# A change to a kernel

A Trainium2 kernel in raw Bass for eight cores. Each change is traced through the code before it is run; then its result is given, and at the end why.

## The inputs

From the reference program:

~~~python
kernel_name = 'mk_adj_resnorm_d2_adj_r2_e01957'
_drawn_inputs = setup_inputs
def setup_inputs(seed: int=0):
    np.random.seed(seed)
    _w = jnp.asarray
    def _rec_inputs():
        import jax
        import jax.numpy as jnp
        _gk = jax.random.key(seed)
        x = -0.0002928 + 1 * jax.random.normal(jax.random.fold_in(_gk, 1), (2048, 512), jnp.float32)
        _a = jax.random.bernoulli(jax.random.fold_in(_gk, 2), 0.000976562, (2048, 2048))
        _a = jnp.logical_or(_a, jnp.swapaxes(_a, -1, -2))
        _a = jnp.logical_or(_a, jnp.eye(2048, dtype=bool))
        _af = _a.astype(jnp.float32)
        adj = _af
        return (x, adj)
    x, adj = _rec_inputs()
    def _L0_gnn_setup():
        import jax, jax.numpy as jnp
        import numpy as np
        N = 2048
        D_IN = 512
        H = 16
        DH = D_IN // H
        ALPHA = 0.2
        MASK_VAL = -65500.0
        key = jax.random.key(seed)
        ks = jax.random.split(key, 7)
        x = jax.random.normal(ks[0], (N, D_IN), dtype=jnp.float32)
        adj = jax.random.randint(ks[1], (N, N), 0, 2).astype(jnp.float32)
        s = 1.0 / np.sqrt(D_IN)
        W_seq = jax.random.normal(ks[2], (D_IN, D_IN), dtype=jnp.float32) * s
        a1 = jax.random.normal(ks[3], (DH,), dtype=jnp.float32) / np.sqrt(DH)
        a2 = jax.random.normal(ks[4], (DH,), dtype=jnp.float32) / np.sqrt(DH)
        W_out = jax.random.normal(ks[5], (D_IN, D_IN), dtype=jnp.float32) * s
        b_out = jax.random.normal(ks[6], (D_IN,), dtype=jnp.float32) * 0.01
        return {'x': x, 'adj': adj, 'W_seq': W_seq, 'a1': a1, 'a2': a2, 'W_out': W_out, 'b_out': b_out}
    _L0_gnn_all = _L0_gnn_setup()
    _L0_gnn_in = {k: v for k, v in _L0_gnn_all.items() if k in ('W_seq', 'a1', 'a2', 'W_out', 'b_out')}
    del _L0_gnn_all
    def _L1_gnn_setup():
        import jax, jax.numpy as jnp
        import numpy as np
        N = 4096
        IN_FEATURES = 512
        OUT_FEATURES = 512
        key = jax.random.key(seed)
        k_x, k_adj, k_w, k_b = jax.random.split(key, 4)
        x = jax.random.normal(k_x, (N, IN_FEATURES), dtype=jnp.float32)
        adj = jax.random.uniform(k_adj, (N, N), dtype=jnp.float32)
        stdv = 1.0 / np.sqrt(OUT_FEATURES)
        weight = jax.random.uniform(k_w, (IN_FEATURES, OUT_FEATURES), dtype=jnp.float32, minval=-stdv, maxval=stdv)
        bias = jax.random.uniform(k_b, (OUT_FEATURES,), dtype=jnp.float32, minval=-stdv, maxval=stdv)
        return {'x': x, 'adj': adj, 'weight': weight, 'bias': bias}
    _L1_gnn_all = _L1_gnn_setup()
    _L1_gnn_in = {k: v for k, v in _L1_gnn_all.items() if k in ('weight', 'bias')}
    del _L1_gnn_all
    return {'x': x, 'adj': adj, 'L0_gnn_W_seq': _L0_gnn_in['W_seq'], 'L0_gnn_a1': _L0_gnn_in['a1'], 'L0_gnn_a2': _L0_gnn_in['a2'], 'L0_gnn_W_out': _L0_gnn_in['W_out'], 'L0_gnn_b_out': _L0_gnn_in['b_out'], 'L1_gnn_weight': _L1_gnn_in['weight'], 'L1_gnn_bias': _L1_gnn_in['bias']}
def setup_inputs(seed=0):
    import zlib
    import numpy as np
    out = dict(_drawn_inputs(seed))
    spreads = {}
    factors = {'L0_gnn_b_out': 3.896, 'L1_gnn_bias': 3.878}
    for name, (base, spread) in spreads.items():
        noise = np.random.default_rng([zlib.crc32(name.encode()), seed]).standard_normal(out[name].shape)
        drawn = base * np.exp(spread * noise) if base else spread * noise
        out[name] = jnp.asarray(drawn.astype(out[name].dtype))
    for name, factor in factors.items():
        out[name] = (out[name] * factor).astype(out[name].dtype)
    return out
~~~

## The kernel

This version passes the check below. Parts that the changes do not touch are left out, as marked.

~~~python
import numpy as np
import concourse.bass as bass
from concourse import mybir
from contextlib import ExitStack
P = 128
N = 2048
D = 512
H = 16
DH = D // H
T = N // P
KC = D // P
CORES = 8
OWN = N // CORES
OT = OWN // P
HALVES = 2
OTHER = T - OT
NR = 1024
RT = NR // P
LISTED = NR - OWN
K = 8
LONG_K = K - 1
# ... lines 22 to 28 stand in the diff
RSTD_AT = 4
HELPED = (SETS - 2, SETS - 1)
HELP = 3
AHEAD = 6
# ... lines 33 to 39 stand in the diff
CV = 2 * C
CW = 2 * CV
CH = 4
NCH = T // CH
BANK = 512
TB = BANK // CW
AG = [(0, 6), (6, 11), (11, 16)]
SLOPE = 0.2
STEEP = 2.0 ** 40
UP = 64.0
FP8_ONE = 56
BY_GPSIMD = [f"edges_in{u}" for u in range(ROWS)] + ["al_in"]
# ... lines 52 to 56 left out
fp8, u8, u32, i32 = mybir.dt.float8e4, mybir.dt.uint8, mybir.dt.uint32, mybir.dt.int32
# ... lines 58 to 65 left out
    def sb(self, name, shape, dt):
        return self.ctx.enter_context(self.nc.sbuf_tensor(name, shape, dt))
    def pb(self, name, shape, dt):
        return self.ctx.enter_context(self.nc.psum_tensor(name, shape, dt))
    def sem(self, name):
        if (self.stage, name) not in self.sems:
            taken = self.again.pop() if self.again else self.nc.alloc_semaphore(f"{self.stage}_{name}")
            self.sems[self.stage, name] = taken
        return self.sems[self.stage, name]
# ... lines 75 to 81 left out
        self.idb = r.sb("idb", [P, P], fp16)
        self.w16 = [[r.sb(f"w_{m}{w}", [P, KC, D], fp16) for w in ("h", "l")] for m in ("out", "gcn")]
        self.bias = r.sb("bias", [P, 2, D], fp32)
        self.x1 = r.sb("x1_own", [P, OT, D], fp32)
        self.g16 = [r.sb(f"edge_sums_{w}", [P, KC, OWN], fp16) for w in ("h", "l")]
class Lists:
    def __init__(self, nc, ctx, io):
        r = Room(nc, ctx, "lists", io)
        self.edges = r.sb("edge_nodes", [P, SETS, K], u32)
# ... lines 91 to 97 stand in the diff
        self.from_own = r.sb("from_own", [P, RT, OWN], fp16)
        self.long_row = r.sb("long_row", [P, RT, P], fp16)
        self.s1 = r.sb("s1", [P, SETS, H], fp32)
        self.xr = r.sb("xr", [P, RT, D], fp32)
        self.x_own_in = r.sem("x_own_in")
# ... lines 103 to 122 stand in the diff
        prod = sb("prod", [P, KC, 2, D], fp32)
        junk = prod[:, 0].rearrange("p a n -> p (a n)").bitcast(fp16)
        wp16 = [sb(f"w{w}", [P, KC, WX], fp16) for w in ("h", "l")]
        av = sb("av", [P, 2, DH], fp32)
        wa = sb("wa", [P, KC, 2 * H], fp32)
        al = prod[:, 2:4].rearrange("p k a n -> p (k a n)").rearrange("p (t i) -> p t i", t=RT)
        own16 = sb("own16", [P, OT, N], fp16)
        w2f = (own16[:].rearrange("p t n -> p (t n)").bitcast(fp32).rearrange("p (k n) -> p k n", k=KC), wf[:])
        picks = sb("picks", [P, OTHER, RC], fp8)
# ... lines 132 to 136 left out
        ids = sb("ids", [P, OTHER, 2], fp16)
        before = sb("before", [P, P], fp16)
        one_each = sb("one_each", [P, OTHER], fp32)
        flag = sb("flag", [P, OTHER], fp32)
        flag16 = sb("flag16", [P, OTHER + 1], fp16)
        sofar = sb("sofar", [P, OTHER + 1], fp16)
        far = sb("far", [P, OTHER], fp32)
        rank = sb("rank", [P, OTHER], fp32)
        idx_own = sb("idx_own", [P, RT], u32)
# ... lines 146 to 152 stand in the diff
        long_far = sb("long_far", [P, RT], fp32)
        long_rank = sb("long_rank", [P, RT], fp32)
        long_picks = sb("long_picks", [P, RT, P], fp16)
        long_data = sb("long_data", [P, RT, 2], fp16)
        psq = [pb(f"psq{u}", [P, D], fp32) for u in range(2)]
        psc = [pb(f"psc{u}", [P, 2 * H], fp32) for u in range(2)]
        small = pb("small", [P, BANK], fp32)
        plong = pb("plong", [P, RT, P], fp16)
        counts = small[:, 0:OTHER + 1]
# ... lines 162 to 164 left out
        long_at = small[:, 80:82]
# ... lines 166 to 169 left out
        edges_in = [sem(f"edges_in{u}") for u in range(ROWS)]
# ... lines 171 to 173 left out
        filled = sem("filled")
        consts_ready = sem("consts_ready")
# ... lines 176 to 186 left out
        scored = sem("scored")
        tile_scored = sem("tile_scored")
        tile_in = [sem(f"tile_in{u}") for u in range(STAGED)]
        seen_counted = sem("seen_counted")
        flag_step = sem("flag_step")
        counted = sem("counted")
        picked = sem("picked")
        listing = sem("listing")
        idx_step = sem("idx_step")
# ... lines 196 to 204 stand in the diff
        long_listed = sem("long_listed")
        long_turned = sem("long_turned")
        block = ctx.enter_context(nc.Block())
        @block.sync
        def _(sp):
            def load_x(b):
                if b == 2:
                    sp.wait_ge(x_split, 2)
                sp.dma_start(xs[b], io["x_t"].rearrange("(k p) n -> p k n", p=P)[:, :, b * CB:(b + 1) * CB]
# ... lines 214 to 220 left out
            for t in range(OT):
                sp.dma_start(rows[t], io["adj"][t * P:(t + 1) * P, :]).then_inc(own_edges_in[t], 16)
# ... lines 223 to 227 left out
            for m, name in enumerate(("b_out", "b_gcn")):
# ... lines 229 to 239 left out
                                 ).then_inc(own_al_in, 16)
                sp.wait_ge(tile_staged, t + 1)
                sp.wait_ge(tile_scored, t + 1)
                sp.dma_start(table[:, t, :], staged[t % STAGED]).then_inc(tile_in[t % STAGED], 16)
            for u in range(STAGED):
                sp.wait_ge(tile_in[u], 16 * len(range(u, T, STAGED)))
            sp.wait_ge(bias_loaded, 32)
        @block.gpsimd
        def _(pool):
# ... lines 249 to 257 stand in the diff
                           allow_small_or_imprecise_dtypes=True).then_inc(consts_ready, 1)
            nc.gpsimd.iota(ranks[:], pattern=[[1, RC]], base=0, channel_multiplier=0,
                           allow_small_or_imprecise_dtypes=True).then_inc(consts_ready, 1)
# ... lines 261 to 267 stand in the diff
            pool.wait_ge(a_loaded, 32)
            pool.wait_ge(w_loaded, 16)
            for k in range(KC):
                for a in range(2):
# ... lines 272 to 308 stand in the diff
                nc.gpsimd.indirect_dma_start(lists.xr[:, t, :], None, io["x_rows"],
                                             bass.IndirectOffsetOnAxis(ap=idx[:, t:t + 1], axis=0)
                                             ).then_inc(lists.x_listed_in, 16)
        @block.scalar
        def _(act):
            def x_cut(b):
                act.wait_ge(x_loaded[b], 16)
                if b >= 2:
                    act.wait_ge(projected, BLOCK * (b - 1))
                    act.wait_ge(scored, BLOCK * (b - 1))
                for c in np.split(np.arange(CB), 2 if b == 0 else 1):
                    at = slice(c[0], c[-1] + 1)
                    nc.scalar.activation(xp[0][:, :, b % 2, at], xs[b][:, :, at], ACT.Copy).then_inc(x_high, 1)
# ... lines 322 to 334 left out
            def count(t):
                if t < OT:
                    act.wait_ge(own_edges_in[t], 16)
                else:
                    act.wait_ge(edges_in[t % ROWS], 16 * ((t - OT) // ROWS + 1))
# ... lines 340 to 342 left out
                nc.scalar.activation(own16[:, t] if t < OT else junk, rows[t % ROWS], ACT.Copy,
# ... lines 344 to 387 left out
        def _(dve):
            def x_low(b):
                for j, c in enumerate(np.split(np.arange(CB), 2 if b == 0 else 1)):
                    at = slice(c[0], c[-1] + 1)
                    dve.wait_ge(x_high, b + 2 if b else j + 1)
                    nc.vector.tensor_tensor(xp[1][:, :, b % 2, at], xs[b][:, :, at], xp[0][:, :, b % 2, at],
                                            ALU.subtract).then_inc(x_split, 1)
            def w2_low(m):
                dve.wait_ge(w2_high[m], 1)
                nc.vector.scalar_tensor_tensor(kept.w16[m][1][:], w2f[m], UP, kept.w16[m][0][:], ALU.mult, ALU.subtract)
            def wa_sum(k):
# ... lines 399 to 429 stand in the diff
            nc.vector.tensor_scalar(far[:], flag[:], -NEVER, NEVER, ALU.mult, ALU.add).then_inc(flag_step, 1)
            dve.wait_ge(counted, 1)
            dve.wait_ge(flag_step, 4)
            nc.vector.tensor_tensor(rank[:], counts[:, 0:OTHER], far[:], ALU.add).then_inc(flag_step, 1)
            nc.vector.tensor_scalar(lists.verdict[:, 0:1], counts[:, OTHER:OTHER + 1], float(LISTED), None, ALU.is_gt)
            dve.wait_ge(consts_ready, 3)
            dve.wait_ge(flag_step, 5)
            for t in range(OTHER):
                nc.vector.tensor_scalar(picks[:, t, :], ranks[:], rank[:, t:t + 1], None, ALU.is_equal,
# ... lines 439 to 442 left out
            nc.vector.tensor_copy(idx[:, OT:RT], listed_at[:, :, 0]).then_inc(idx_ready, 1)
            nc.vector.tensor_scalar(pad[:, OT:RT], listed_at[:, :, 1], -float(N), float(N), ALU.mult,
                                    ALU.add).then_inc(idx_step, 1)
            nc.vector.tensor_scalar(lists.idx_s1[:, OT:RT], listed_at[:, :, 0], float(TABLE // H), None, ALU.mult)
            nc.vector.tensor_copy(listed[:, OT:RT], listed_at[:, :, 1]).then_inc(idx_step, 1)
            nc.vector.tensor_copy(long_data[:, OT:RT, 0], listed_at[:, :, 0]).then_inc(idx_step, 1)
            dve.wait_ge(idx_step, 1)
            nc.vector.tensor_tensor(idx_own[:, OT:RT], listed_at[:, :, 0], pad[:, OT:RT], ALU.add).then_inc(idx_ready, 1)
            for k in range(1, KC):
                wa_sum(k)
            dve.wait_ge(wa_high, 1)
# ... lines 454 to 477 stand in the diff
                                           ALU.mult).then_inc(long_step, 1)
            dve.wait_ge(long_step, 2)
            nc.vector.tensor_copy(long16[:, 0:RT], is_long[:]).then_inc(long_step, 1)
            nc.vector.tensor_tensor_scan(long_sofar[:, 1:RT + 1], one_each[:, 0:RT], is_long[:], 0.0, ALU.mult,
                                         ALU.add).then_inc(long_step, 1)
            nc.vector.tensor_scalar(long_far[:], is_long[:], -NEVER, NEVER, ALU.mult, ALU.add).then_inc(long_step, 1)
            dve.wait_ge(long_counted, 1)
            dve.wait_ge(long_step, 5)
            nc.vector.tensor_tensor(long_rank[:], long_counts[:, 0:RT], long_far[:], ALU.add).then_inc(long_step, 1)
            nc.vector.tensor_scalar(lists.verdict[:, 1:2], long_counts[:, RT:RT + 1], float(P), None, ALU.is_gt)
            dve.wait_ge(long_step, 6)
            for t in range(RT):
                nc.vector.tensor_scalar(long_picks[:, t, :], ranks[:, 0:P], long_rank[:, t:t + 1], None,
                                        ALU.is_equal).then_inc(long_picked, 1)
# ... lines 492 to 498 stand in the diff
            def x_tile(x, k, t):
                return xp[x][:, k, t // BLOCK % 2, t % BLOCK * P:(t % BLOCK + 1) * P]
            def project(t):
                pe.wait_ge(x_split, t // BLOCK + 2 if t >= BLOCK // 2 else 1)
                if t >= 2:
                    pe.wait_ge(tile_staged, t - 1)
                for k in range(KC):
                    for m, (x, w) in enumerate(PARTS):
# ... lines 507 to 509 left out
            def score(t):
                if t >= 2:
                    pe.wait_ge(tile_scored, t - 1)
                for k in range(KC):
                    for m, (x, w) in enumerate(PARTS):
# ... lines 515 to 517 left out
            def count_long():
                pe.wait_ge(long_step, 5)
                nc.tensor.matmul(long_counts, before[:], long16[:], start=True, stop=False)
                nc.tensor.matmul(long_counts, lists.ones16[:], long_sofar[:], start=False, stop=True).then_inc(long_counted, 1)
            def list_long():
                pe.wait_ge(long_picked, RT)
                for t in range(RT):
                    last = nc.tensor.matmul(long_at, long_picks[:, t, :], long_data[:, t, :], start=(t == 0),
                                            stop=(t == RT - 1))
                last.then_inc(long_listed, 1)
                for t in range(RT):
                    last = nc.tensor.transpose(plong[:, t, :], long_picks[:, t, :], kept.idb[:])
# ... lines 530 to 536 stand in the diff
                    last = nc.tensor.matmul(seen[:, j:j + 1], own16[:, t, OWN + j * P:OWN + (j + 1) * P],
                                            lists.ones16[:, 0:1], start=(t == 0), stop=(t == OT - 1))
            last.then_inc(seen_counted, 1)
            pe.wait_ge(consts_ready, 5)
            pe.wait_ge(flag_step, 3)
            nc.tensor.matmul(counts, before[:], flag16[:], start=True, stop=False)
            nc.tensor.matmul(counts, lists.ones16[:], sofar[:], start=False, stop=True).then_inc(counted, 1)
            for t in range(1, BLOCK):
                project(t)
# ... lines 546 to 559 left out
                score(t)
            for t in range(2 * BLOCK, T):
                project(t)
                score(t)
            count_long()
            list_long()
def attend_lists(nc, kept, lists, io):
    with ExitStack() as ctx:
        r = Room(nc, ctx, "lists", io)
# ... lines 569 to 576 stand in the diff
        es = sb("es", [P, 2, K, H], fp32)
        el = sb("el", [P, 2, K, H], fp32)
        ed = sb("ed", [P, 2, K, H], fp32)
        ew = sb("ew", [P, 2, K, H], fp32)
        den = sb("den", [P, SETS, H], fp32)
        den16 = sb("den16", [P, 2, H], fp16)
        long_den = sb("long_den", [P, RT, H], fp32)
        part = sb("part", [P, 2, D], fp16)
        rec = sb("rec", [P, 2, 2, H], fp32)
# ... lines 586 to 599 left out
        gmx = sb("gmx", [2 * H, 1], fp32)
        grow = sb("grow", [1, 2 * H], fp32)
        x1r = sb("x1r", [P, 2, D], fp32)
        xp = sb("xp", [P, 2, 2, D], fp16)
        pacc = [pb(f"pacc{u}", [P, D], fp32) for u in range(4)]
        ph = pb("ph", [P, 2, KC, P], fp16)
        pm = pb("pm", [P, D], fp32)
        pg = [pb(f"pg{u}", [P, 2, OWN], fp32) for u in range(2)]
# ... lines 608 to 616 stand in the diff
        max_turned = sem("max_turned")
        max_row = sem("max_row")
        max_spread = sem("max_spread")
        bounded = sem("bounded")
        longer_counted = sem("longer_counted")
        judged = sem("judged")
        s1_in = [sem(f"s1_in{u}") for u in range(BUFFERS)]
        nodes_in = [sem(f"nodes_in{u}") for u in range(BUFFERS)]
        guarded = sem("guarded")
# ... lines 626 to 663 left out
        def edges_of(n):
            return LONG_K if ORDER[n] == LONG else K
# ... lines 666 to 671 left out
        def mixed_in(n):
            if n == FIRST_MIXED:
                return [t for t in range(RT) if ORDER.index(t) < n]
            return [t for t in range(RT) if ORDER.index(t) == n - 1 >= FIRST_MIXED]
# ... lines 676 to 681 left out
        def _(pool):
            def fetch(n):
                for k in range(edges_of(n)):
                    nc.gpsimd.indirect_dma_start(
                        nodes[:, n % BUFFERS, k, :], None, io["table"],
                        bass.IndirectOffsetOnAxis(ap=lists.edges[:, ORDER[n], k:k + 1], axis=0)
                    ).then_inc(nodes_in[n % BUFFERS], 16)
            def fetch_scores(n):
                if ORDER[n] >= OT:
                    nc.gpsimd.indirect_dma_start(
# ... lines 692 to 694 left out
            def rstd(t):
# ... lines 696 to 699 left out
                nc.gpsimd.tensor_tensor(ve[:, u], mv[:, u, 1:2], consts[:, 0:1], ALU.add).then_inc(rstd_step, 1)
# ... lines 701 to 705 left out
            def weigh_last(n):
                pool.wait_ge(e_ready, n + 1)
                first, at = by_dve(n), (2 * HELP - 1) * HELPED.index(n)
                for k in range(first, K):
                    v = nodes[:, n % BUFFERS, k, 2 * H:TABLE].rearrange("p (h d) -> p h d", h=H)
                    nc.gpsimd.tensor_tensor(v, v, spread(el[:, n % 2, k, :][:, :, None], [P, H, DH]),
                                            ALU.mult).then_inc(last_weighed, 1)
                for j, k in enumerate(range(first + 1, K)):
                    pool.wait_ge(last_weighed, at + HELP + j)
                    total = nodes[:, n % BUFFERS, first, 2 * H:TABLE]
                    nc.gpsimd.tensor_tensor(total, total, nodes[:, n % BUFFERS, k, 2 * H:TABLE],
                                            ALU.add).then_inc(last_weighed, 1)
            for c, value in enumerate((EPS, -0.5, -1.0)):
                nc.gpsimd.memset(consts[:, c:c + 1], value).then_inc(consts_set, 1)
            pool.wait_ge(consts_set, 3)
            nc.gpsimd.indirect_dma_start(lists.rows[LONG % ROWS], None, io["adj"],
                                         bass.IndirectOffsetOnAxis(ap=idx[:, LONG:LONG + 1], axis=0)
                                         ).then_inc(lists.long_edges_in, 16)
            for n in range(SETS + RSTD_AT + 1):
                for t in mixed_in(n - RSTD_AT):
                    rstd(t)
                if n < SETS:
                    if n >= BUFFERS:
                        pool.wait_ge(set_summed, n - BUFFERS + 1)
                    fetch_scores(n)
                    if ORDER[n] == LONG:
                        pool.wait_ge(long_found, 1)
                    fetch(n)
# ... lines 734 to 736 left out
        def _(act):
# ... lines 738 to 769 left out
            for n in SLOTS:
                if n - 1 == ORDER.index(LONG):
                    act.wait_ge(den_ready, n)
                    nc.scalar.activation(den16[:, 0], den[:, LONG], ACT.Copy).then_inc(part_high, 1)
# ... lines 774 to 799 left out
        def _(dve):
            def edge_scores(n):
# ... lines 802 to 804 left out
                nc.vector.tensor_tensor(top_s[:, s], s1[:, s], kept.G[:, H:2 * H], ALU.add).then_inc(top_ready, 1)
# ... lines 806 to 808 left out
                nc.vector.tensor_tensor(es[:, u, 0:c], nodes[:, n % BUFFERS, 0:c, H:2 * H],
                                        spread(s1[:, s:s + 1, :], [P, c, H]), ALU.add).then_inc(e_sum, 1)
# ... lines 811 to 824 left out
            def edge_weights(n):
                s, u, c = ORDER[n], n % 2, edges_of(n)
                dve.wait_ge(e_exp, n + 1)
                nc.vector.tensor_tensor(el[:, u, 0:c], ew[:, u, 0:c], spread(lists.is_edge[:, s, 0:c][:, :, None], [P, c, H]),
                                        ALU.mult).then_inc(e_ready, 1)
            def edge_sum(n):
                dve.wait_ge(e_ready, n + 1)
                nc.vector.tensor_reduce(den[:, ORDER[n]], el[:, n % 2, 0:edges_of(n)].rearrange("p k h -> p h k"), AX.X,
                                        ALU.add).then_inc(den_ready, 1)
# ... lines 834 to 839 left out
            def den_sum(t):
# ... lines 841 to 844 left out
                nc.vector.tensor_tensor(rec[:, t % 2, 0], den[:, t], long_den[:, t], ALU.add).then_inc(rec_step, 1)
# ... lines 846 to 848 left out
            def normalise(t):
# ... lines 850 to 852 left out
                nc.vector.tensor_tensor(ht[:, u].rearrange("p (h d) -> p h d", h=H),
                                        bank(ORDER.index(t))[:].rearrange("p (h d) -> p h d", h=H),
# ... lines 855 to 858 left out
            def biased(t):
                dve.wait_ge(mixed, t + 1)
                nc.vector.scalar_tensor_tensor(y[:, t % 2], pm[:], 1.0 / UP, kept.bias[:, 0, :], ALU.mult,
                                               ALU.add).then_inc(y_ready, 1)
            def elu(t):
                u = t % 2
                dve.wait_ge(y_exp, t + 1)
                nc.vector.scalar_tensor_tensor(ye[:, u], y[:, u], 0.0, ye[:, u], ALU.max, ALU.add).then_inc(y_elu, 1)
            def add_x(t):
# ... lines 868 to 875 left out
                nc.vector.scalar_tensor_tensor(z[:, u], ye[:, u], -1.0, lists.xr[:, t, :], ALU.add,
                                               ALU.add).then_inc(z_ready, 1)
# ... lines 878 to 880 left out
            def variance(t):
                dve.wait_ge(stats_ready, t + 1)
                nc.vector.bn_aggr(mv[:, t % 2], st[:, t % 2]).then_inc(var_ready, 1)
            def x_last(t):
                if t == RT - 1:
                    dve.wait_ge(rstd_ready, t + 1)
                    nc.vector.tensor_scalar(x1(t), z[:, t % 2], mv[:, t % 2, 0:1], rs[:, t % 2], ALU.subtract,
                                            ALU.mult).then_inc(x1_ready, 1)
            def x_low(t):
# ... lines 890 to 906 stand in the diff
                dve.wait_ge(max_turned, 1)
                nc.vector.tensor_reduce(gmx[:], pmax[0:2 * H, 0:P], AX.X, ALU.max).then_inc(row_max, 1)
                dve.wait_ge(max_turned, 2)
                nc.vector.tensor_copy(grow[:], pmax[0:1, 0:2 * H]).then_inc(max_row, 1)
                dve.wait_ge(max_spread, 1)
                nc.vector.tensor_copy(kept.G[:], pmax[:, 0:2 * H]).then_inc(bounded, 1)
            def judge():
                dve.wait_ge(longer_counted, 1)
                nc.vector.tensor_copy(lists.verdict[:, 2:3], longer_at).then_inc(judged, 1)
                dve.wait_ge(judged, 1)
                nc.vector.tensor_reduce(kept.dense[:], lists.verdict[:], AX.X, ALU.max)
            def part_low(n):
                dve.wait_ge(part_high, 1)
                nc.vector.tensor_tensor(den16[:, 1], den[:, LONG], den16[:, 0], ALU.subtract).then_inc(part_split, 1)
# ... lines 921 to 936 left out
            for n in SLOTS:
# ... lines 938 to 960 left out
                if n - 1 == ORDER.index(LONG):
# ... lines 962 to 991 left out
        def _(pe):
            def sum_edges(n, ks):
                last = None
                for k in ks:
                    if k < by_dve(n):
                        pe.wait_ge(weighed, weighed_before(n) + k + 1)
                    else:
                        pe.wait_ge(last_weighed, (2 * HELP - 1) * (HELPED.index(n) + 1))
                    if k == 0 and n >= 4:
                        if ORDER[n - 4] == LONG:
# ... lines 1002 to 1004 left out
                    last = nc.tensor.matmul(bank(n)[:], kept.idf[:], nodes[:, n % BUFFERS, k, 2 * H:TABLE], start=(k == 0),
                                            stop=(ORDER[n] == LONG and k == LONG_K - 1))
                return last
            def add_long(t):
                for w in range(2):
                    last = nc.tensor.matmul(bank(ORDER.index(t))[:], lists.long_row[:, t, :], part[:, w], start=False,
# ... lines 1011 to 1020 left out
            def mix(t):
# ... lines 1022 to 1024 left out
                for k in range(KC):
                    for m, (x, w) in enumerate(PARTS):
# ... lines 1027 to 1046 left out
            pe.wait_ge(long_found, 2)
            nc.tensor.matmul(longer_at, lists.ones16[:], longer[:], start=True, stop=True).then_inc(longer_counted, 1)
            for n in SLOTS:
                now = mixed_in(n)
                ks = [] if n >= SETS else range(edges_of(n) if n not in HELPED else by_dve(n) + 1)
                if n - 1 == ORDER.index(LONG):
# ... lines 1053 to 1080 left out
                if ks:
                    sum_edges(n, ks[-3:]).then_inc(set_summed, 1)
                    if n > ORDER.index(LONG):
# ... lines 1084 to 1105 left out
def dense_values(nc, kept, ways, io):
    with ExitStack() as ctx:
        r = Room(nc, ctx, "dense_values", io)
        sb, pb, sem = r.sb, r.pb, r.sem
        V, S2, sc = ways.V, ways.S2, kept.sc
        xs = V[:].rearrange("p t h c -> p (t h c)")[:, 0:2 * KC * N].bitcast(fp32).rearrange("p (k n) -> p k n", k=KC)
        xp = [sb(f"dx{w}", [P, KC, N], fp16) for w in ("h", "l")]
# ... lines 1113 to 1117 left out
        s1r = sb("s1r", [H, N], fp32)
# ... lines 1119 to 1137 left out
        def _(sp):
            sp.dma_start(wf[:], io["w_seq"].rearrange("(k p) n -> p k n", p=P)).then_inc(w_loaded, 16)
            for k in range(KC):
                sp.dma_start(xs[:, k, :], io["x_t"][k * P:(k + 1) * P, :]).then_inc(x_loaded[k], 16)
# ... lines 1142 to 1145 left out
        def _(act):
# ... lines 1147 to 1151 left out
            for k in range(KC):
                act.wait_ge(x_loaded[k], 16)
                nc.scalar.activation(xp[0][:, k], xs[:, k], ACT.Copy).then_inc(x_high, 1)
# ... lines 1155 to 1159 left out
        def _(dve):
# ... lines 1161 to 1169 left out
            for k in range(KC):
                dve.wait_ge(x_high, k + 1)
                nc.vector.tensor_tensor(xp[1][:, k], xs[:, k], xp[0][:, k], ALU.subtract).then_inc(x_split, 1)
# ... lines 1173 to 1191 left out
        def _(pe):
# ... lines 1193 to 1198 left out
            for t in range(T):
                if t >= 2:
                    pe.wait_ge(scaled, 2 * t - 2)
                for k in range(KC):
                    for m, (x, w) in enumerate(PARTS):
# ... lines 1204 to 1206 left out
def dense_rows(nc, kept, ways, io, half):
    with ExitStack() as ctx:
        r = Room(nc, ctx, "dense_rows", io)
        sb, pb, sem = r.sb, r.pb, r.sem
        AB, adjT = ways.AB, ways.adjT
        at = sb(f"at{half}", [P, 2, N], fp32)
        ab = sb(f"ab{half}", [P, 2, N], fp16)
# ... lines 1214 to 1218 left out
        edges_in = [sem(f"edges_in{u}") for u in range(2)]
# ... lines 1220 to 1228 left out
        def _(sp):
# ... lines 1230 to 1234 left out
            for t in range(RT):
# ... lines 1236 to 1238 left out
                sp.dma_start(at[:, t % 2], io["adj"][n:n + P, :]).then_inc(edges_in[t % 2], 16)
            sp.wait_ge(heads_in, 32)
        @block.gpsimd
        def _(pool):
            pool.wait_ge(al_in, 16)
            nc.gpsimd.tensor_copy(ways.al[:], alf[:])
            for t in range(RT):
                pool.wait_ge(edges_in[t % 2], 16 * (t // 2) + 16)
# ... lines 1247 to 1250 left out
        def _(act):
            act.wait_ge(row_step, 4)
            nc.scalar.activation(ea[:], ea[:], ACT.Exp).then_inc(row_exp, 1)
            for t in range(RT):
                for f in range(2):
                    act.wait_ge(edges_turned, 2 * t + f + 1)
                    nc.scalar.activation(adjT[:, t, f * (T // 2):(f + 1) * (T // 2), :], pat[f][:], ACT.Copy,
                                         scale=float(FP8_ONE)).then_inc(edges_out, 1)
        @block.vector
        def _(dve):
            nc.vector.tensor_tensor(t1[:], kept.sc[:, half * RT:(half + 1) * RT, 0, :],
                                    spread(kept.G[:, None, H:2 * H], [P, RT, H]), ALU.add).then_inc(row_step, 1)
# ... lines 1263 to 1295 left out
def dense_attend(nc, ways, io, half):
    with ExitStack() as ctx:
        r = Room(nc, ctx, "dense_attend", io)
        sb, pb, sem = r.sb, r.pb, r.sem
# ... lines 1300 to 1320 left out
        def join(eng, ops, h):
            a = h % 2
            eng.wait_ge(head_out, 2 * h + 2)
            ops.tensor_tensor(pair[:].rearrange("p t s c -> p t (s c)"), esum[a][:, :, 0:CV],
                              esum[a][:, :, CV:CW], ALU.add).then_inc(joined, 1)
# ... lines 1326 to 1328 left out
            for s in range(2):
                eng.wait_ge(pair_step, 3 * h + s + 1)
                ops.tensor_tensor(hid[:, :, h, :], hid[:, :, h, :], pair[:, :, s, :], ALU.add).then_inc(pair_step, 1)
# ... lines 1332 to 1364 left out
        def _(dve):
# ... lines 1366 to 1370 left out
            for h in range(H):
# ... lines 1372 to 1377 left out
                def sign(c):
                    for j in range(CH * c, CH * c + CH // 2):
                        ins = nc.vector.tensor_scalar(edge[a][:, j, :], s1b[a][:], S2[:, h, 0, j:j + 1],
                                                      float(FP8_ONE), ALU.is_gt, ALU.mult)
                    ins.then_inc(dve_sign, 1)
                sign(0)
                for c in range(NCH):
# ... lines 1385 to 1388 left out
                    e = edge[a][:, CH * c:CH * (c + 1), :].rearrange("p j (t i) -> p j t i", t=RT).bitcast(u32)
                    m = adjT[:, :, CH * c:CH * (c + 1), :].rearrange("p t j i -> p j t i").bitcast(u32)
# ... lines 1391 to 1430 left out
        def _(pool):
            def join_plain(it):
                pool.wait_ge(plain_out, 3 * it + 3)
                nc.gpsimd.tensor_tensor(plain[:], asum[:, :, 0:C], asum[:, :, C:CV], ALU.add).then_inc(plain_joined, 1)
# ... lines 1435 to 1448 left out
def dense_finish(nc, kept, ways, io, half):
    with ExitStack() as ctx:
        r = Room(nc, ctx, "dense_finish", io)
        sb, pb, sem = r.sb, r.pb, r.sem
# ... lines 1453 to 1489 left out
        def _(pool):
# ... lines 1491 to 1495 left out
            def rstd(t):
                u = t % 2
                pool.wait_ge(var_ready, t + 1)
                nc.gpsimd.tensor_tensor(ve[:, u], mv[:, u, 1:2], consts[:, 0:1], ALU.add).then_inc(eps_added, 1)
# ... lines 1500 to 1551 left out
        def _(dve):
# ... lines 1553 to 1555 left out
            def biased(t):
                dve.wait_ge(mixed, t + 1)
                nc.vector.scalar_tensor_tensor(y[:, t % 2], pm[t % 2][:], 1.0 / UP, kept.bias[:, 0, :], ALU.mult,
                                               ALU.add).then_inc(y_ready, 1)
            def elu(t):
                u = t % 2
                dve.wait_ge(y_exp, t + 1)
                nc.vector.scalar_tensor_tensor(ye[:, u], y[:, u], 0.0, ye[:, u], ALU.max, ALU.add).then_inc(y_elu, 1)
                dve.wait_ge(y_elu, t + 1)
                dve.wait_ge(x_in[t], 16)
                nc.vector.scalar_tensor_tensor(z[:, u], ye[:, u], -1.0, xr[:, t, :], ALU.add, ALU.add).then_inc(z_ready, 1)
# ... lines 1567 to 1588 left out
            for k in range(KC):
                if half == 0:
                    nc.vector.tensor_copy(ways.sums[:, k], pg[k][:])
                else:
                    nc.vector.tensor_tensor(ways.sums[:, k], ways.sums[:, k], pg[k][:], ALU.add).then_inc(sums_out, 1)
# ... lines 1594 to 1598 left out
        def _(pe):
# ... lines 1600 to 1607 left out
            def mix(t):
# ... lines 1609 to 1611 left out
                for k in range(KC):
                    for m, (x, w) in enumerate(PARTS):
# ... lines 1614 to 1629 left out
def write_own(nc, kept, io):
    with ExitStack() as ctx:
        r = Room(nc, ctx, "write", io)
        sb, pb, sem = r.sb, r.pb, r.sem
# ... lines 1634 to 1655 left out
        def _(pool):
            nc.gpsimd.memset(consts[:, 0:1], EPS).then_inc(consts_set, 1)
            nc.gpsimd.memset(consts[:, 1:2], -0.5).then_inc(consts_set, 1)
            for t in range(OT):
                nc.gpsimd.tensor_tensor(xb[:, t], kept.x1[:, t], kept.bias[:, 1, :], ALU.add).then_inc(xb_ready, 1)
            pool.wait_ge(consts_set, 2)
            for t in range(OT):
                pool.wait_ge(var_ready, t + 1)
                nc.gpsimd.tensor_tensor(ve[:, t], mv[:, t, 1:2], consts[:, 0:1], ALU.add).then_inc(eps_added, 1)
# ... lines 1665 to 1667 left out
        def _(dve):
            for t in range(OT):
                dve.wait_ge(mixed, t + 1)
                dve.wait_ge(xb_ready, t + 1)
                nc.vector.scalar_tensor_tensor(z[:, t], po[t][:], 1.0 / UP, xb[:, t], ALU.mult, ALU.add).then_inc(z_ready, 1)
# ... lines 1673 to 1681 left out
        def _(pe):
            for t in range(OT):
                for k in range(KC):
                    for m, (x, w) in enumerate(PARTS):
# ... lines 1686 to 1688 left out
INPUTS = {"x_t": [D, N], "x_rows": [N, D], "adj": [N, N], "own_cols": [N + P, OWN], "w_seq": [D, D], "a1": [DH],
          "a2": [DH], "w_out": [D, D], "b_out": [D], "w_gcn": [D, D], "b_gcn": [D]}
def build_program():
    nc = bass.Bass("TRN2", target_bir_lowering=False)
    io = {name: nc.dram_tensor(name, shape, fp32, kind="ExternalInput").ap() for name, shape in INPUTS.items()}
    io["out"] = nc.dram_tensor("out", [OWN, D], fp32, kind="ExternalOutput").ap()
    io["table"] = nc.dram_tensor("table", [N, TABLE], fp32, kind="Internal").ap()
    io["s1_rows"] = nc.dram_tensor("s1_rows", [H, N], fp32, kind="Internal").ap()
# ... lines 1697 to 1710 left out
def kernel(x, adj, L0_gnn_W_seq, L0_gnn_a1, L0_gnn_a2, L0_gnn_W_out, L0_gnn_b_out, L1_gnn_weight, L1_gnn_bias):
    from concourse.bass_utils import run_bass_kernel_spmd
    x, adj = np.asarray(x), np.asarray(adj)
# ... lines 1714 to 1717 left out
    for c in range(CORES):
        x_c = np.roll(x, -OWN * c, axis=0)
        adj_c = np.roll(adj, (-OWN * c, -OWN * c), axis=(0, 1))
        own_cols = np.concatenate([adj_c[0:OWN].T, np.zeros((P, OWN), adj.dtype)])
        in_maps.append({"x_t": np.ascontiguousarray(x_c.T), "x_rows": np.ascontiguousarray(x_c),
                        "adj": np.ascontiguousarray(adj_c), "own_cols": np.ascontiguousarray(own_cols), **shared})
    res = run_bass_kernel_spmd(build_program(), in_maps, core_ids=list(range(CORES)))
    return np.concatenate([res.results[c]["out"] for c in range(CORES)], axis=0)
~~~

## The check

Each version is built for the chip and then run in the instruction-level simulator with its race detector on. The run must end, and the outputs must be finite and agree with the reference within bounds. A version can fail by a data race, a semaphore race, a deadlock, NaN or inf, wrong values, a read of memory that it has not written, or a refusal by the build. The simulator fills memory that was never written with NaN and refuses most reads of bytes that still belong to an earlier tile. The race detector takes semaphore waits and drains, with what follows from them, as order. Queue order serves between TensorE's matmuls and transposes, except in the row-tile case below; on another engine it does not order a compute instruction's write after an earlier compute instruction's read, whatever the distance. It also counts as data races, when nothing orders them, two engines on one PSUM bank and 32-partition quadrant, reads included; two matmuls from different row tiles of one tiling mode into one bank and quadrant; and two Pool instructions in which different Q7 cores both read or both write the same 16 partitions, the cores being counted from each operand's start partition. A wait on an engine's compute instruction covers its earlier compute instructions. Most reads of SBUF or PSUM bytes last written under another tensor's name are refused, padding included.

## Change 1, to the kernel above

~~~diff
--- before.py
+++ after.py
@@ -22,7 +22,7 @@
 LONG = RT
 SETS = RT + 1
 BUFFERS = 4
-CODED = [0, 1, 4, 7]
+ROW = N + K
 ORDER = [0, LONG] + list(range(1, RT))
 FIRST_MIXED = 2
 LATE_WEIGHTS = FIRST_MIXED + 1
@@ -33,7 +33,7 @@
 TABLE = D + 2 * H
 BLOCK = 4
 STAGED = 8
-ROWS = 3
+ROWS = 4
 CB = BLOCK * P
 NB = N // CB
 C = DH + 1
@@ -91,7 +91,8 @@
         self.is_edge = r.sb("is_edge", [P, SETS, K], fp32)
         self.idx = r.sb("idx", [P, SETS], u32)
         self.idx_s1 = r.sb("idx_s1", [P, SETS], u32)
-        self.long_least = r.sb("long_least", [P, 1], fp32)
+        self.long_last = r.sb("long_last", [P, 1], fp32)
+        self.eight_ones = r.sb("eight_ones", [P, K], fp32)
         self.verdict = r.sb("verdict", [P, 3], fp32)
         self.ones_row = r.sb("ones_row", [1, P], fp32)
         self.ones16 = r.sb("ones16", [P, P], fp16)
@@ -103,20 +104,23 @@
         self.x_listed_in = r.sem("x_listed_in")
         self.long_edges_in = r.sem("long_edges_in")
         features, held = KC * 2 * CB, BUFFERS * K * TABLE
-        room = r.sb("room", [P, max(held, features + (ROWS + 3) * N)], fp32)
+        room = r.sb("room", [P, max(held, features + (ROWS + 1) * ROW + N)], fp32)
         self.nodes = room[:, 0:held].rearrange("p (u k c) -> p u k c", u=BUFFERS, k=K)
         xs = room[:, 0:features].rearrange("p (u k n) -> p u k n", k=KC, u=2)
         self.xs = [xs[:, 0], xs[:, 1], xs[:, 0], self.xr[:, OT:OT + KC]]
-        edges = room[:, features:features + (ROWS + 3) * N].rearrange("p (u n) -> p u n", n=N)
-        self.rows = [edges[:, u] for u in range(ROWS)]
-        self.node1 = edges[:, ROWS]
-        self.code = [edges[:, ROWS + 1 + u] for u in range(2)]
+        edges = room[:, features:features + (ROWS + 1) * ROW].rearrange("p (u n) -> p u n", n=ROW)
+        self.rows = [edges[:, u, 0:N] for u in range(ROWS)]
+        self.rows_ended = [edges[:, u] for u in range(ROWS)]
+        self.row_ends = edges[:, :, N:ROW]
+        self.rest = edges[:, ROWS, 0:N]
+        self.rest_ended = edges[:, ROWS]
+        self.node = room[:, features + (ROWS + 1) * ROW:features + (ROWS + 1) * ROW + N]
 def prepare(nc, kept, lists, io):
     with ExitStack() as ctx:
         r = Room(nc, ctx, "prepare", io)
         sb, pb, sem = r.sb, r.pb, r.sem
         sc = kept.sc
-        xs, rows, code, node1, idx = lists.xs, lists.rows, lists.code, lists.node1, lists.idx
+        xs, rows, idx = lists.xs, lists.rows, lists.idx
         RC = (RT - OT) * P
         xp = [sb(f"x{w}", [P, KC, 2, CB], fp16) for w in ("h", "l")]
         wf = sb("wf", [P, KC, D], fp32)
@@ -146,7 +150,7 @@
         pad = sb("pad", [P, RT], fp32)
         listed = sb("listed", [P, RT], fp32)
         degree = sb("degree", [P, RT], fp32)
-        top = sb("top", [P, RT, K], fp32)
+        found = sb("found", [P, RT, K], u32)
         is_long = sb("is_long", [P, RT], fp32)
         long16 = sb("long16", [P, RT + 1], fp16)
         long_sofar = sb("long_sofar", [P, RT + 1], fp16)
@@ -196,9 +200,7 @@
         idx_ready = sem("idx_ready")
         al_in = sem("al_in")
         degreed = sem("degreed")
-        coded_by_dve = sem("coded_by_dve")
-        coded = sem("coded")
-        topped = sem("topped")
+        searched = sem("searched")
         long_step = sem("long_step")
         long_counted = sem("long_counted")
         long_picked = sem("long_picked")
@@ -249,9 +251,11 @@
             for m in (before, ids, kept.idf, kept.idb, lists.ones16, lists.ones_row, one_each):
                 nc.gpsimd.memset(m[:], 1.0).then_inc(filled, 1)
             nc.gpsimd.memset(listed[:, 0:OT], 1.0).then_inc(filled, 1)
+            nc.gpsimd.memset(lists.row_ends, 1.0).then_inc(filled, 1)
+            nc.gpsimd.memset(lists.eight_ones[:], 1.0).then_inc(filled, 1)
             for m in (flag16[:, OTHER:OTHER + 1], sofar[:, 0:1], long16[:, RT:RT + 1], long_sofar[:, 0:1]):
                 nc.gpsimd.memset(m, 0.0).then_inc(filled, 1)
-            pool.wait_ge(filled, 12)
+            pool.wait_ge(filled, 14)
             nc.gpsimd.affine_select(out=before[:], in_=before[:], compare_op=ALU.is_gt, fill=0.0, base=0,
                                     pattern=[[1, P]], channel_multiplier=-1).then_inc(consts_ready, 1)
             nc.gpsimd.iota(ids[:, :, 0], pattern=[[P, OTHER]], base=OWN, channel_multiplier=1,
@@ -261,7 +265,7 @@
             for m in (kept.idf, kept.idb):
                 nc.gpsimd.affine_select(out=m[:], in_=m[:], compare_op=ALU.is_equal, fill=0.0, base=0,
                                         pattern=[[-1, P]], channel_multiplier=1).then_inc(consts_ready, 1)
-            nc.gpsimd.iota(node1, pattern=[[1, N]], base=1, channel_multiplier=0,
+            nc.gpsimd.iota(lists.node, pattern=[[1, N]], base=0, channel_multiplier=0,
                            allow_small_or_imprecise_dtypes=True).then_inc(consts_ready, 1)
             nc.gpsimd.iota(long_data[:, 0:OT, 0], pattern=[[P, OT]], base=0, channel_multiplier=1,
                            allow_small_or_imprecise_dtypes=True).then_inc(consts_ready, 1)
@@ -272,37 +276,22 @@
                     nc.gpsimd.tensor_tensor(prod[:, k, a].rearrange("p (h d) -> p h d", h=H),
                                             wf[:, k].rearrange("p (h d) -> p h d", h=H),
                                             spread(av[:, a:a + 1, :], [P, H, DH]), ALU.mult).then_inc(multiplied, 1)
-            others = [t for t in range(RT) if t not in CODED]
             def fetch_edges(t):
                 if t >= ROWS:
                     pool.wait_ge(degreed, t - ROWS + 1)
-                    if t - ROWS in CODED:
-                        pool.wait_ge(coded_by_dve, CODED.index(t - ROWS) + 1)
-                    else:
-                        pool.wait_ge(coded, others.index(t - ROWS) + 1)
+                    pool.wait_ge(searched, t - ROWS + 1)
                 nc.gpsimd.indirect_dma_start(rows[t % ROWS], None, io["adj"],
                                              bass.IndirectOffsetOnAxis(ap=idx[:, t:t + 1], axis=0)
                                              ).then_inc(edges_in[t % ROWS], 16)
-            def encode(t):
-                pool.wait_ge(edges_in[t % ROWS], 16 * ((t - OT) // ROWS + 1))
-                pool.wait_ge(topped, t - 1)
-                pool.wait_ge(consts_ready, 6)
-                nc.gpsimd.tensor_tensor(code[t % 2], rows[t % ROWS], node1, ALU.mult).then_inc(coded, 1)
             def fetch_columns(t):
                 nc.gpsimd.indirect_dma_start(al[:, t, :], None, io["own_cols"],
                                              bass.IndirectOffsetOnAxis(ap=idx_own[:, t:t + 1], axis=0)
                                              ).then_inc(al_in, 16)
             pool.wait_ge(idx_ready, 2)
-            for t in range(OT, OT + ROWS):
+            for t in range(OT, RT):
                 fetch_edges(t)
             pool.wait_ge(wa_step, KC)
-            for t in range(OT, OT + ROWS):
-                fetch_columns(t)
-            for j, t in enumerate(others):
-                encode(t)
-                if OT + ROWS + j < RT:
-                    fetch_edges(OT + ROWS + j)
-            for t in range(OT + ROWS, RT):
+            for t in range(OT, RT):
                 fetch_columns(t)
             pool.wait_ge(x_split, NB + 1)
             for t in range(OT, RT):
@@ -399,31 +388,24 @@
                 dve.wait_ge(multiplied, 2 * k + 2)
                 nc.vector.tensor_reduce(wa[:, k], prod[:, k].rearrange("p a (h d) -> p (a h) d", h=H), AX.X,
                                         ALU.add).then_inc(wa_step, 1)
-            def encode(t):
+            def search(t):
                 if t < OT:
                     dve.wait_ge(own_edges_in[t], 16)
                 else:
                     dve.wait_ge(edges_in[t % ROWS], 16 * ((t - OT) // ROWS + 1))
-                    dve.wait_ge(topped, t - 1)
-                nc.vector.tensor_tensor(code[t % 2], rows[t % ROWS], node1, ALU.mult).then_inc(coded_by_dve, 1)
-            def highest(t):
-                if t in CODED:
-                    dve.wait_ge(coded_by_dve, CODED.index(t) + 1)
-                else:
-                    dve.wait_ge(coded, len([m for m in range(t + 1) if m not in CODED]))
-                nc.vector.max(top[:, t, :], code[t % 2]).then_inc(topped, 1)
+                nc.vector.max_index(found[:, t, :], lists.eight_ones[:], lists.rows_ended[t % ROWS]).then_inc(searched, 1)
             for k in range(0, KC, 2):
                 dve.wait_ge(w_high, k // 2 + 1)
                 nc.vector.scalar_tensor_tensor(wp16[1][:, k:k + 2, 0:D], wf[:, k:k + 2], UP, wp16[0][:, k:k + 2, 0:D],
                                                ALU.mult, ALU.subtract).then_inc(w_split, 1)
             x_low(0)
-            dve.wait_ge(consts_ready, 6)
+            dve.wait_ge(filled, 14)
             for t in range(OT):
-                encode(t)
+                search(t)
             dve.wait_ge(seen_counted, 1)
             nc.vector.tensor_scalar(flag[:], seen, 0.0, None, ALU.is_gt).then_inc(flag_step, 1)
             dve.wait_ge(flag_step, 1)
-            dve.wait_ge(filled, 12)
+            dve.wait_ge(filled, 14)
             nc.vector.tensor_copy(flag16[:, 0:OTHER], flag[:]).then_inc(flag_step, 1)
             nc.vector.tensor_tensor_scan(sofar[:, 1:OTHER + 1], one_each[:], flag[:], 0.0, ALU.mult,
                                          ALU.add).then_inc(flag_step, 1)
@@ -454,24 +436,21 @@
             dve.wait_ge(wa_step, KC)
             nc.vector.scalar_tensor_tensor(wp16[1][:, :, D:WX], wa[:], UP, wp16[0][:, :, D:WX], ALU.mult,
                                            ALU.subtract).then_inc(wa_split, 1)
-            highest(0)
-            highest(1)
             w2_low(1)
             x_low(2)
-            highest(2)
-            encode(4)
-            highest(3)
-            highest(4)
+            search(2)
+            search(3)
             x_low(3)
-            highest(5)
+            search(4)
+            search(5)
             w2_low(0)
-            encode(7)
-            highest(6)
-            highest(7)
-            dve.wait_ge(topped, RT)
-            nc.vector.tensor_scalar(lists.is_edge[:, 0:RT], top[:], 0.0, None, ALU.is_gt)
-            nc.vector.tensor_scalar(lists.edges[:, 0:RT], top[:], -1.0, 0.0, ALU.add, ALU.max)
-            nc.vector.tensor_copy(long_data[:, :, 1], top[:, :, K - 1]).then_inc(long_step, 1)
+            search(6)
+            search(7)
+            dve.wait_ge(searched, RT)
+            nc.vector.tensor_scalar(lists.is_edge[:, 0:RT], found[:], float(N), None, ALU.is_lt)
+            nc.vector.scalar_tensor_tensor(lists.edges[:, 0:RT], found[:], float(N), found[:], ALU.is_lt, ALU.mult)
+            nc.vector.tensor_scalar(long_data[:, :, 1], found[:, :, K - 1], -1.0, float(N), ALU.mult,
+                                    ALU.add).then_inc(long_step, 1)
             dve.wait_ge(degreed, RT)
             dve.wait_ge(idx_step, 3)
             nc.vector.scalar_tensor_tensor(is_long[:], degree[:], float(K), listed[:], ALU.is_gt,
@@ -492,7 +471,7 @@
             dve.wait_ge(long_listed, 1)
             nc.vector.tensor_copy(idx[:, LONG:LONG + 1], long_at[:, 0:1])
             nc.vector.tensor_scalar(lists.idx_s1[:, LONG:LONG + 1], long_at[:, 0:1], float(TABLE // H), None, ALU.mult)
-            nc.vector.tensor_copy(lists.long_least[:], long_at[:, 1:2])
+            nc.vector.tensor_scalar(lists.long_last[:], long_at[:, 1:2], -1.0, float(N), ALU.mult, ALU.add)
             nc.vector.tensor_copy(lists.s1[:, 0:OT], sc[:, 0:OT, 0, :])
         @block.tensor
         def _(pe):
@@ -530,7 +509,7 @@
                 last.then_inc(long_turned, 1)
             pe.wait_ge(w_split, KC // 2)
             project(0)
-            pe.wait_ge(filled, 12)
+            pe.wait_ge(filled, 14)
             pe.wait_ge(degreed, OT)
             for j in range(OTHER):
                 for t in range(OT):
@@ -569,8 +548,7 @@
         sb, pb, sem = r.sb, r.pb, r.sem
         nodes, s1, idx = lists.nodes, lists.s1, lists.idx
         wh, wl = kept.w16[0]
-        node1, code = lists.node1, lists.code
-        top2 = sb("top2", [P, K], fp32)
+        found2 = sb("found2", [P, K], u32)
         longer = sb("longer", [P, 1], fp16)
         guard = sb("guard", [P, SETS, H], fp32)
         top_s = sb("top_s", [P, SETS, H], fp32)
@@ -608,9 +586,8 @@
         pden = pm[:, 0:RT * H].rearrange("p (t h) -> p t h", t=RT)
         longer_at = pm[:, RT * H:RT * H + 1]
         pmax = pm[:, RT * H + P:RT * H + 2 * P]
-        numbered = sem("numbered")
-        long_coded = sem("long_coded")
-        long_topped = sem("long_topped")
+        long_masked = sem("long_masked")
+        long_searched = sem("long_searched")
         long_found = sem("long_found")
         node_max = sem("node_max")
         row_max = sem("row_max")
@@ -890,17 +867,16 @@
                 dve.wait_ge(x1_ready, 2 * t + 2)
                 nc.vector.tensor_tensor(xp[:, t % 2, 1], x1(t), xp[:, t % 2, 0], ALU.subtract).then_inc(x_split, 1)
             def find_long():
-                nc.vector.scalar_tensor_tensor(code[0], node1, lists.long_least[:], node1, ALU.is_lt,
-                                               ALU.mult).then_inc(numbered, 1)
-                dve.wait_ge(numbered, 1)
                 dve.wait_ge(lists.long_edges_in, 16)
-                nc.vector.tensor_tensor(code[1], lists.rows[LONG % ROWS], code[0], ALU.mult).then_inc(long_coded, 1)
-                dve.wait_ge(long_coded, 1)
-                nc.vector.max(top2[:], code[1]).then_inc(long_topped, 1)
-                dve.wait_ge(long_topped, 1)
-                nc.vector.tensor_scalar(lists.edges[:, LONG], top2[:], -1.0, 0.0, ALU.add, ALU.max).then_inc(long_found, 1)
-                nc.vector.tensor_scalar(lists.is_edge[:, LONG], top2[:], 0.0, None, ALU.is_gt)
-                nc.vector.tensor_scalar(longer[:], top2[:, LONG_K:K], 0.0, None, ALU.is_gt).then_inc(long_found, 1)
+                nc.vector.scalar_tensor_tensor(lists.rest, lists.node, lists.long_last[:], lists.rows[LONG % ROWS],
+                                               ALU.is_gt, ALU.mult).then_inc(long_masked, 1)
+                dve.wait_ge(long_masked, 1)
+                nc.vector.max_index(found2[:], lists.eight_ones[:], lists.rest_ended).then_inc(long_searched, 1)
+                dve.wait_ge(long_searched, 1)
+                nc.vector.scalar_tensor_tensor(lists.edges[:, LONG], found2[:], float(N), found2[:], ALU.is_lt,
+                                               ALU.mult).then_inc(long_found, 1)
+                nc.vector.tensor_scalar(lists.is_edge[:, LONG], found2[:], float(N), None, ALU.is_lt)
+                nc.vector.tensor_scalar(longer[:], found2[:, LONG_K:K], float(N), None, ALU.is_lt).then_inc(long_found, 1)
             def bound_scores():
                 nc.vector.tensor_reduce(smax[:], kept.sc[:].rearrange("p t s h -> p (s h) t"), AX.X,
                                         ALU.max).then_inc(node_max, 1)
~~~

### Trace

1. The diff, hunk by hunk.
 - Constants: `CODED` goes; `ROW = N + K` = 2056; `ROWS` goes from 3 to 4.
 - `Lists`: `long_least` becomes `long_last`; `eight_ones` [P, 8] is new. `room` is re-cut into 4 + 1 rows of 2056 words (`rows`, `rows_ended`, `row_ends`, `rest`, `rest_ended`) and `node`. `node1` and `code` go.
 - `prepare`: `top` fp32 becomes `found` u32; `coded_by_dve`, `coded`, `topped` become `searched`. Pool gets two memsets, and `filled` is awaited at 14. Pool's `encode` goes, and all row fetches precede all column fetches.
 - Vector: `encode`/`highest` become `search` with `max_index`; `is_edge`, `edges` and `long_data` are derived from `found`.
 - Tensor: one wait moves to `filled` 14.
 - `attend_lists`: `top2` becomes `found2`, with new `long_masked` and `long_searched`; `find_long` is rewritten over `rest` and `node`.

2. Geometry of `room`, in fp32 words. `CB` = 4*128 = 512, so `features` = 4*2*512 = 4096. `TABLE` = 512+32 = 544, so `held` = 4*8*544 = 17408. The new need is 4096 + 5*2056 + 2048 = 16424, below 17408. The old need was 4096 + 6*2048 = 16384, so the tensor keeps its size. New places: `rows[0]` 4096..6143 (its ends to 6151), `rows[1]` from 6152, `rows[2]` from 8208, `rows[3]` from 10264, `rest` 12320..14367 (ends to 14375), `node` 14376..16423. Node buffers take 4352 words each: buffer 0 is 0..4351, buffer 1 4352..8703, buffer 2 8704..13055, buffer 3 13056..17407.

3. Does `filled` reach 14? Seven memsets in the first loop, `listed`, `row_ends`, `eight_ones`, and four zero memsets: 7+1+1+1+4 = 14. `dve.wait_ge(filled, 14)` stands before the first `search`, so `eight_ones` and the row ends are written under their own names before being read. Row loads cover `edges[:, u, 0:N]` only, and so leave the ends alone.

4. Slot reuse in `prepare`, with four slots. `fetch_edges(2)` and `(3)` go to slots 2 and 3 without a wait. `fetch_edges(4)` goes to slot 0 after `degreed` 1 and `searched` 1; `(7)` goes to slot 3 after `searched` 4, which is `search(3)`. The reader of t=6 awaits `edges_in[2]` at 16*((6-2)//4+1) = 32, after fetches 2 and 6. Both prior readers of a slot, ScalarE's count and the vector search, are awaited before its next write.

5. Could the reordered Pool fetches deadlock? Pool now stops at fetch 6 until `search(2)`, which follows `x_low(2)`. Ahead of that, `wa_sum` needs `multiplied`, which Pool finishes before any fetch. `search(2)` and `search(3)` need only fetches already issued; `search(4)` and `search(5)` likewise free nothing that Pool holds back. Column fetches come after. Much of ScalarE's order and the readers of `al_in` are left out, so only the printed lines can be followed, and they make no cycle.

6. What do the list values become? A row of 0 and 1 followed by eight ones always offers eight matches for the value 1.0, if the search gives successive positions for repeated values; the Trainium skill does not say how repeats are treated. A position of at least 2048 means no edge, and `is_lt` times `found` makes such an entry node 0. `long_data` carries 2048 − position, from −7 to 2048, exact in fp16; `long_last` restores the position. Unfilled slots give 0, hence 2048, and `node > 2048` masks everything. This agrees with `is_edge`.

7. Now the second stage, where `room` holds edge rows and node buffers together. `LONG % ROWS` was 8 % 3 = 2 and is now 8 % 4 = 0. Pool issues first `nc.gpsimd.indirect_dma_start(lists.rows[LONG % ROWS], None, io["adj"], ...)`, writing 4096..6143 and incrementing `long_edges_in`. Which node fetches may run before the vector engine has finished with that row?

8. Trip n=0 of Pool's loop. `mixed_in(-4)` needs `ORDER.index(t) == -5 >= 2`, which is empty, so no `rstd`. `n >= BUFFERS` is false, so `set_summed` is not awaited. `ORDER[0]` = 0, below `OT` = 2, so `fetch_scores` does nothing. `ORDER[0] == LONG` is false, so `long_found` is not awaited. `fetch(0)` then runs at once with `edges_of(0)` = 8: k=7 writes `nodes[:, 0, 7, :]`, words 3808..4351.

9. That meets `rows[0]` in 4096..4351, which are adjacency columns 0..255 of the long row. Two DMA writes to the same words are in flight: the long row's and the node table's for k=7. Pool waits on neither `long_edges_in` nor anything else between them; the wait on `consts_set` stands before both. The skill's DMA page states that DMAs through one engine or queue are not ordered as to their writes, and that only the completion semaphore gives order. So the shared queue does not close it.

10. The reader is exposed too. `find_long` awaits `long_edges_in` 16 and then reads `lists.rows[LONG % ROWS]`, words 4096..6143, into `rest`. Nothing orders that read with the k=7 write, which increments only `nodes_in[0]`. The wait on `long_found` comes at n=1, too late for n=0.

11. Was the old layout exposed alike? There the long row was `rows[2]` at 8192..10239; buffer 0 ends at 4351. Buffer 1 did reach 8192..8703, but n=1 is the `LONG` trip and awaits `long_found`. The overlap is therefore new, made by `ROWS = 4` moving the long row to slot 0, with features 256 words shorter than one node buffer.

12. The other new second-stage places: `rest` and `node` lie in buffers 2 and 3, fetched at n=2 and n=3, after Pool's `long_found` wait at n=1. That increment follows `long_searched`, hence the reads of `rest` and `node`. The vector chain `long_masked` then `long_searched` orders mask, search and use. Those close.

13. Weighing: the printed lines contain one definite fault, unordered accesses to words 4096..4351 of `room`, present on every schedule because no wait stands between the writers. Wrong edges in the long lists could follow from it, but the race comes before any output is compared. The forecast is a data race in `attend_lists`, between the long row's DMA (or its read in `find_long`) and `fetch(0)` at k=7.

Verdict before the run: it fails with a data race (chance of passing: 4 in 100).

### Result

The version failed with a data race.

~~~text
RaceCondition: Single-core race (core 0)
WRITE(room) without proper synchronization with prior op WRITE(room) that updates lists_long_edges_in to 16, but this WRITE only waited on lists_long_edges_in >= 0. Both are SDMA packets (numbered per (queue, engine) ring, over the whole run, in the order their producers registered them): prior is packets on SWDGE queue 0 (qPoolDynamic) engines 0,1,2,3,4,5,6,7,8,9,10,11,12,13,14,15 (#18 on engine 0); current is packets on SWDGE queue 0 (qPoolDynamic) engines 0,1,2,3,4,5,6,7,8,9,10,11,12,13,14,15 (#26 on engine 0): same ring (engine 0), but no packet from #18 up to (not including) #26 carries D [cut]
Prior Instruction I-1066 :  PL DMACopy out=[dt.float32@room_set+4096:[[17408, 128], [1, 2048]]] in=[dt.float32@adj_set:[[2048, 2048], [1, 2048]], dt.uint32@idx_set+8:[[9, 128], [1, 1]], R[Pool_last_index]] queue=qPoolDynamic mode=Copy oob_is_err=True cce_op=AluOpType.bypass single_packet=False ant_dge_precooked=False  update:S[lists_long_edges_in]+=16
Current Instruction I-1082 :  PL DMACopy out=[dt.float32@room_set+3808:[[17408, 128], [1, 544]]] in=[dt.float32@table_set:[[544, 2048], [1, 544]], dt.uint32@edge_nodes_set+7:[[72, 128], [1, 1]], R[Pool_last_index]] queue=qPoolDynamic mode=Copy oob_is_err=True cce_op=AluOpType.bypass single_packet=False ant_dge_precooked=False  update:S[lists_nodes_in0]+=16
~~~

## Trying a fix

Steps 7 to 9 found this: I-1066 is the long row at `room` word 4096, packet #18; I-1082 is `fetch(0)` at k=7, word 3808, 544 words, packet #26. The message's end is cut. Both uses of `LONG % ROWS` need one row outside node buffer 0.

~~~diff
--- before.py
+++ after.py
@@ -696,5 +696,5 @@
                 nc.gpsimd.memset(consts[:, c:c + 1], value).then_inc(consts_set, 1)
             pool.wait_ge(consts_set, 3)
-            nc.gpsimd.indirect_dma_start(lists.rows[LONG % ROWS], None, io["adj"],
+            nc.gpsimd.indirect_dma_start(lists.rows[ROWS - 1], None, io["adj"],
                                          bass.IndirectOffsetOnAxis(ap=idx[:, LONG:LONG + 1], axis=0)
                                          ).then_inc(lists.long_edges_in, 16)
@@ -869,5 +869,5 @@
             def find_long():
                 dve.wait_ge(lists.long_edges_in, 16)
-                nc.vector.scalar_tensor_tensor(lists.rest, lists.node, lists.long_last[:], lists.rows[LONG % ROWS],
+                nc.vector.scalar_tensor_tensor(lists.rest, lists.node, lists.long_last[:], lists.rows[ROWS - 1],
                                                ALU.is_gt, ALU.mult).then_inc(long_masked, 1)
                 dve.wait_ge(long_masked, 1)
~~~

`rows[3]` covers words 10264 to 12311, inside buffer 2 alone. `fetch(2)` comes after Pool's wait on `long_found` at n=1, and that count follows the load and the masking read. `rest` and `node` lie in buffers 2 and 3 and close likewise. No count or space total changes. The main risk is hidden until now: whether `max_index` gives successive positions for eight equal values, and the `found` arithmetic in u32. A pass is likely. Chance of passing: 83 in 100.

The patched version passed the check.

The pass confirms that the named pair no longer meets and that the check found no second fault behind it on these inputs; the patched version was not run on a chip. The patch cures the fault: the row moves to words that the node gathers reach only after `long_found`. No wait is added, and no overlap or part of the change is given up. It also bears out the `max_index` and u32 steps in the simulator.

## Why change 1 failed

The deciding rule is the DMA page's in the Trainium skill: the writes of two DMAs on one queue are unordered, and only the completion semaphore orders them. Before the change, `ROWS = 3` put the long row at 8192..10239, clear of buffer 0; buffer 1 overlapped it, but n=1 waits on `long_found`.

A chip could be harmed: whichever write lands last leaves wrong adjacency columns 0..255 or wrong node columns 288..543 for k=7 (not run). Even with the writes in order, `find_long` could read overwritten columns.

The trace in hindsight. Steps 7 to 9 decided it. One range in step 6 is too wide: "from −7 to 2048" is not the range of `long_data[:, :, 1]`. It holds 2048 minus the eighth match, whose position is at least 7 and, as every row has its diagonal edge, at most 2054, so −6 to 2041. The conclusion on fp16 stands. Successive matches were left open in step 6 and are now borne out in the simulator by the patched version. Step 5 left ScalarE's order open; that version ran to its end. The second exposure of step 10, the read in `find_long`, is gone too, since the row now lies outside buffer 0.

To carry over. When a slot count changes and a buffer is chosen by a modulo of it, recompute the chosen slot's words against every view that shares the storage in the next stage, and check which wait guards each overlap, at that stage's first trips too, where the waits for reuse are skipped.
